# Decoder block: self-attention, cross-attention and slot-routed experts

A Trainium2 kernel in raw Bass, and a series of changes to it. Each change is traced through the code, then its result is given.

The kernel runs a transformer decoder block in stages, each with its own buffers, semaphores and one instruction stream per engine. In `attend_context`, PE, ACT and DVE walk the same steps over 64 batches, with scores for batch n, values for batch n - 2 and the projection for batch n - 3 in one step. Queries and keys are split into high and low parts, stored to DRAM by SP and reloaded in packed form into the two `pack` buffers. One PSUM tensor, `psM`, serves five kinds of PE result in turn, and `take_bank` makes PE wait for the reader of the previous one. Inside a stage, order between engines comes from counted semaphores.

## The inputs

The reference program's inputs, by name, type and shape:

~~~text
x: float32 [64, 128, 128]
ctx_768: float32 [64, 77, 96]
mask_BxS2_bf1: bool [64, 77]
L0_attn_W_qkv: float32 [128, 384]
L0_attn_b_qkv: float32 [384]
L0_attn_W_proj: float32 [128, 128]
L0_attn_b_proj: float32 [128]
L0_xattn_Wq: float32 [128, 128]
L0_xattn_Wk: float32 [96, 128]
L0_xattn_Wv: float32 [96, 128]
L0_xattn_Wo: float32 [128, 128]
L0_ffn_phi_w: float32 [2048, 128]
L0_ffn_phi_b: float32 [2048]
L0_ffn_expert_w: float32 [64, 128, 128]
L0_ffn_expert_b: float32 [64, 128]
~~~

## The kernel

This version passes the check below. Parts that the changes do not touch are left out, as marked.

~~~python
from contextlib import ExitStack
import numpy as np
import concourse.bass as bass
from concourse import mybir
ALU = mybir.AluOpType
ACT = mybir.ActivationFunctionType
X = mybir.AxisListType.X
F32 = mybir.dt.float32
F32R = mybir.dt.float32r
F16 = mybir.dt.float16
BF16 = mybir.dt.bfloat16
U8 = mybir.dt.uint8
B, S, D = 64, 128, 128
TOKENS = B * S
J, JP, CD = 77, 78, 96
HEADS, HD = 16, 8
SCALE = float(HD) ** -0.5
EXPERTS, SLOTS = 64, 32
NP = EXPERTS * SLOTS
MADE = SLOTS // 2
EPS = 1e-5
FILL = float(np.uint32(0x7F7F0000).view(np.float32))
T_01, T_025, T_085, T_095 = (float(np.float32(np.log(p / (1 - p)))) for p in (0.1, 0.25, 0.85, 0.95))
C_IDENT, C_ROW, C_SEL, C_END = 0, 128, 129, 133
def constants():
    k = np.arange(128)
    c = np.zeros((128, C_END), np.float32)
    c[:, C_IDENT:C_ROW] = np.eye(128)
    c[:, C_ROW] = k % 32 == 3
    c[:, C_SEL:C_END] = k[:, None] % 32 == np.arange(4)[None, :]
    return c
def reach(eng, sem, value):
    if not isinstance(value, int) or value > 0:
        eng.wait_ge(sem, value)
class Store:
    def __init__(self, nc, ctx, stage):
        self.nc, self.ctx, self.stage = nc, ctx, stage
    def sb(self, name, shape, dt=F32):
        return self.ctx.enter_context(self.nc.sbuf_tensor(f"{self.stage}_{name}", shape, dt))
    def ps(self, name, shape, dt=F32):
        return self.ctx.enter_context(self.nc.psum_tensor(f"{self.stage}_{name}", shape, dt))
    def sem(self, name):
        return self.ctx.enter_context(self.nc.semaphore(f"{self.stage}_{name}"))
def setup(nc, io, w):
    with ExitStack() as ctx:
        st = Store(nc, ctx, "setup")
        wT = st.sb("wT", [128, 3, 128])
        wproj = st.sb("wproj", [128, 128])
        bqkv = st.sb("bqkv", [128, 3])
        bproj = st.sb("bproj", [1, 128])
        brep = st.sb("brep", [128, 2, 128])
        ones = st.sb("ones", [128, 128])
        warm = st.sb("warm", [128, 1])
# ... lines 54 to 62 left out
        def _(sync):
            for dst, src in loads:
                sync.dma_start(dst[:], src).then_inc(loaded, 16)
            sync.dma_start(w.mask[:], io["mask"]).then_inc(w.mask_loaded, 16)
        @block.scalar
        def _(act):
            for dst, src in cross_loads:
                act.dma_start(dst[:], src).then_inc(cross_loaded, 16)
            act.wait_ge(rep, 1)
            act.activation(warm[:], ones[:, 0:1], ACT.Exp)
        @block.vector
        def _(dve):
            dve.memset(ones[:], 1.0).then_inc(rep, 1)
            dve.memset(w.neg_half[:], -0.5)
            dve.memset(w.eps[:], EPS)
            dve.wait_ge(loaded, 16 * len(loads))
            dve.wait_ge(rep, 1)
            for n, c in enumerate((0, 2)):
                dve.tensor_scalar(brep[:, n, :], ones[:], bqkv[:, c:c + 1], None, ALU.mult).then_inc(rep, 1)
            dve.tensor_copy(w.ident16[:], w.ident)
            dve.tensor_scalar(w.neg_ident[:], w.ident, -1.0, None, ALU.mult)
            dve.wait_ge(cross_loaded, 16 * len(cross_loads))
            dve.tensor_scalar(w.xqs[:], w.xq[:], SCALE, None, ALU.mult)
            dve.wait_ge(folded, 1)
            dve.tensor_copy(w.m[:], pa[:, 0:128])
            dve.tensor_copy(w.w2a[:, 0:128], pa[:, 128:256])
            dve.tensor_copy(w.cvec[:], pb[:, 0:1])
            dve.tensor_copy(w.w2a[:, 128:129], pb[:, 1:2])
            dve.tensor_copy(w.beta[:], pb[:, 2:3])
            dve.tensor_copy(w.b2[:], pb[:, 128:256]).then_inc(evac, 1)
        @block.tensor
        def _(pe):
            pe.wait_ge(loaded, 16 * len(loads))
            pe.wait_ge(rep, 3)
            pe.matmul(pa[:, 0:128], wT[:, 0, :], wT[:, 1, :], start=True, stop=True)
            pe.matmul(pa[:, 128:256], wT[:, 2, :], wproj[:], start=True, stop=True)
            pe.matmul(pb[:, 0:1], wT[:, 1, :], bqkv[:, 0:1], start=True, stop=True)
            pe.matmul(pb[:, 1:2], wT[:, 0, :], bqkv[:, 1:2], start=True, stop=True)
            pe.matmul(pb[:, 2:3], brep[:, 0, :], bqkv[:, 1:2], start=True, stop=True)
            pe.matmul(pb[:, 128:256], brep[:, 1, :], wproj[:], start=True, stop=False)
            pe.matmul(pb[:, 128:256], ones[0:1, :], bproj[:], start=False, stop=True).then_inc(folded, 1)
def attention(nc, io, w):
    GB = 4
    GROUPS = B // GB
    x_in = io["x"].rearrange("(q b s) d -> q s b d", q=4, s=S)
    with ExitStack() as ctx:
# ... lines 109 to 118 left out
        pr = [st.sb(f"pr{i}", [128, 512]) for i in range(2)]
        sums = [st.sb(f"sums{i}", [128, GB]) for i in range(2)]
        pT = [st.sb(f"pT{i}", [128, 512]) for i in range(2)]
        rinv = st.sb("rinv", [128, GB])
        y = [st.sb(f"y{i}", [128, GB, 128]) for i in range(2)]
# ... lines 124 to 131 left out
        V = psV[:, :, 0:258].rearrange("p i (b e) -> p i b e", b=2)
        xT_loaded = [st.sem("xT_loaded0"), st.sem("xT_loaded1")]
        x_loaded = [st.sem(f"x_loaded{q}") for q in range(4)]
        (u_made, v_made, s_made, uT_ready, v_ready, rb_ready, a_ready, f_ready, p_ready, pT_made, pT_ready,
         o_made, mv_ready, rstd_ready, shift_ready, x1_ready, x1T_made, x1T_kept, low_ready, band_done, f2_done,
         mx_done, y_chain, pool_chain) = (
            st.sem(n) for n in ("u_made", "v_made", "s_made", "uT_ready", "v_ready", "rb_ready", "a_ready",
                                "f_ready", "p_ready", "pT_made", "pT_ready", "o_made", "mv_ready",
                                "rstd_ready", "shift_ready", "x1_ready", "x1T_made", "x1T_kept", "low_ready",
# ... lines 141 to 143 left out
        def residual(g):
            return slice(g * 512, (g + 1) * 512)
        def groups(k, lag):
            return [k - lag] if 0 <= k - lag < GROUPS else []
        STEPS = range(GROUPS + 5)
        @block.gpsimd
        def _(pool):
            for q in range(4):
                pool.dma_start(w.xres[:, q * 2048:(q + 1) * 2048].rearrange("s (b d) -> s b d", d=D), x_in[q])\
                    .then_inc(x_loaded[q], 16)
            for k in STEPS:
                for g in groups(k, 1):
                    pool.wait_ge(band_done, 3 * g + 1)
                    pool.tensor_tensor(band[4][:], band[1][:], band[2][:], ALU.add).then_inc(low_ready, 1)
                for g in groups(k, 3):
                    pool.wait_ge(mv_ready, g + 1)
                    pool.tensor_tensor(veps[:], mv[g % 2][:, :, 1], w.eps[:, 0:GB], ALU.add).then_inc(pool_chain, 1)
                    pool.wait_ge(pool_chain, g + 1)
                    reach(pool, x1_ready, g - 1)
                    pool.tensor_tensor(rstd[g % 2][:], veps[:], w.neg_half[:, 0:GB], ALU.pow).then_inc(rstd_ready, 1)
        @block.sync
        def _(sync):
            for g in range(GROUPS):
                reach(sync, s_made, g - 1)
                sync.dma_start(xTg[g % 2][:], io["xT"][:, residual(g)]).then_inc(xT_loaded[g % 2], 16)
                if g == 1:
                    sync.wait_ge(fill_made, 1)
                    sync.dma_start(w.fill_by_batch, w.fills[:]).then_inc(w.fill_stored, 16)
        @block.tensor
        def _(pe):
            for k in STEPS:
                for g in groups(k, 0):
# ... lines 176 to 180 left out
                    for b in range(GB):
                        ins = pe.matmul(V[:, b // 2, b % 2, :], xTg[g % 2][:, b * 128:(b + 1) * 128], w.w2a[:],
                                        start=True, stop=True, skip_group_check=True)
                    ins.then_inc(v_made, 1)
                for g in groups(k, 2):
                    pe.wait_ge(p_ready, g + 1)
# ... lines 187 to 214 left out
        def _(act):
            for k in STEPS:
# ... lines 217 to 226 left out
                for g in groups(k, 2):
                    act.wait_ge(pT_made, g + 1)
                    reach(act, o_made, g - 1)
                    act.copy(pT[g % 2][:], psT[:]).then_inc(pT_ready, 1)
                for g in groups(k, 5):
                    act.wait_ge(x1T_made, g + 1)
                    act.copy(w.x1T[:, residual(g)], psX[:]).then_inc(x1T_kept, 1)
                for g in groups(k, 0):
                    act.wait_ge(rb_ready, g + 1)
# ... lines 236 to 251 left out
        def _(dve):
            dve.wait_ge(w.mask_loaded, 16)
            dve.memset(w.fills[:, J:JP], -FILL)
            dve.tensor_scalar(w.fills[:, 0:J], w.mask[:], 1.0, FILL, ALU.subtract, ALU.mult).then_inc(fill_made, 1)
            for k in STEPS:
                for g in groups(k, 1):
                    dve.wait_ge(a_ready, g + 1)
# ... lines 259 to 263 left out
                for g in groups(k, 0):
                    dve.wait_ge(v_made, g + 1)
                    reach(dve, a_ready, g)
                    dve.tensor_scalar(rb[:].rearrange("p (i b) -> p i b", i=2), V[:, :, :, 128], w.beta[:], SCALE,
                                      ALU.add, ALU.mult).then_inc(rb_ready, 1)
                    reach(dve, o_made, g - 2)
                    dve.tensor_tensor(vp[g % 3][:].rearrange("p (i b) e -> p i b e", i=2), V[:, :, :, 0:128],
                                      w.b2[:].unsqueeze(1).unsqueeze(1).to_broadcast([128, 2, 2, 128]), ALU.add)\
                       .then_inc(v_ready, 1)
                for g in groups(k, 3):
# ... lines 274 to 277 left out
                    reach(dve, mv_ready, g)
                    dve.reciprocal(rinv[:], sums[g % 2][:]).then_inc(y_chain, 1)
                    dve.wait_ge(o_made, g + 1)
                    dve.wait_ge(y_chain, 3 * g + 1)
# ... lines 282 to 317 left out
def attend_context(nc, io, w):
    PAIRS = B // 2
    HW = 4 * JP
    WIDE = 256 + 2 * JP
    with ExitStack() as ctx:
        st = Store(nc, ctx, "cross")
        cg = [st.sb(f"cg{i}", [CD, 2 * JP]) for i in range(2)]
        qk = [st.sb(f"qk{i}", [128, 2, WIDE], F32R) for i in range(2)]
        pack = [st.sb(f"pack{i}", [128, 4, WIDE], F32R) for i in range(2)]
        vd = [st.sb(f"vd{i}", [128, 8, 160]) for i in range(3)]
        od = st.sb("od", [128, 160])
        mx = [st.sb(f"mx{i}", [128, 128], F32R) for i in range(2)]
        pick = st.sb("pick", [128, 4, JP], F32R)
        mT = st.sb("mT", [128, 128], F32R)
        pT = [st.sb(f"pT{i}", [128, 4, 4, 128]) for i in range(2)]
        rs = st.sb("rs", [128, 128])
        oT = [st.sb(f"oT{i}", [128, 128]) for i in range(2)]
# ... lines 335 to 339 left out
        xp = [st.sb(f"xp{i}", [128, 128]) for i in range(2)]
        halves = nc.dram_tensor("cross_halves", (2, 2, 128, WIDE), F32, kind="Internal").ap()
        psS = st.ps("S", [128, 2, 512])
        psP = st.ps("P", [J, 4, 4, 128])
        psO = st.ps("O", [128, 2, 128])
        psM = st.ps("M", [128, 512])
        QUERY, KEY = slice(0, 256), slice(256, WIDE)
        c_loaded = [st.sem("c_loaded0"), st.sem("c_loaded1")]
        stored = [st.sem("stored0"), st.sem("stored1")]
        packed = [st.sem("packed0"), st.sem("packed1")]
        qk_made, high_ready, low_ready, v_made, vd_ready = (
            st.sem(n) for n in ("qk_made", "high_ready", "low_ready", "v_made", "vd_ready"))
        s_made, mx_ready, m_made, mT_ready, t_made, e_ready, av_made, rs_ready, oT_ready = (
            st.sem(n) for n in ("s_made", "mx_ready", "m_made", "mT_ready", "t_made", "e_ready", "av_made", "rs_ready",
                                "oT_ready"))
        pj_made, y_done, st_done, mv_ready, ve_done, rstd_ready, x2_ready, x2_kept, xT_made, xh_ready, xl_ready = (
            st.sem(n) for n in ("pj_made", "y_done", "st_done", "mv_ready", "ve_done", "rstd_ready", "x2_ready",
                                "x2_kept", "xT_made", "xh_ready", "xl_ready"))
        pack_set, consts_set, od_set = st.sem("pack_set"), st.sem("consts_set"), st.sem("od_set")
        block = ctx.enter_context(nc.Block())
        PACKS = 6 * 16
        STEPS = range(-3, B + 3)
        def is_batch(n):
            return 0 <= n < B
        def projected(n):
            return [(n + 3) // 2] if n % 2 == 1 and 0 <= n + 3 < B else []
        def valued(n):
            return [(n + 2) // 2] if n % 2 == 0 and 0 <= n + 2 < B else []
        def blocks(t):
            return t.rearrange("j c (h e) -> j c h e", e=40)[:, :, :, 0:8]
        def tokens(n):
            return slice(n * 128, n * 128 + 128)
        @block.sync
        def _(sync):
            sync.dma_start(w.phi[:], io["phi"].rearrange("(c r) d -> r c d", r=128)).then_inc(w.phi_loaded, 16)
            sync.dma_start(w.bias[:], io["phi_b"]).then_inc(w.phi_loaded, 16)
            def load_context(r):
                reach(sync, v_made, r - 1)
                sync.dma_start(cg[r % 2][:], io["ctxT"][:, r * 2 * JP:(r + 1) * 2 * JP]).then_inc(c_loaded[r % 2], 16)
            load_context(0)
            sync.wait_ge(pack_set, 2)
            sync.wait_ge(w.fill_stored, 16)
            for r in range(PAIRS):
                if r + 1 < PAIRS:
                    load_context(r + 1)
                sync.wait_ge(low_ready, r + 1)
                sync.dma_start(halves[r % 2].rearrange("h p c -> p h c"), qk[r % 2][:].bitcast(F32))\
                    .then_inc(stored[r % 2], 16)
                sync.wait_ge(stored[r % 2], 16 * (r // 2 + 1))
                reach(sync, t_made, 2 * r - 2)
                own = pack[r % 2][:].bitcast(F32)
                fill = w.fill[r:r + 1].unsqueeze(1).to_broadcast([4, 4, 2 * JP])
                sync.dma_start(own[3:128:32, :, KEY], fill).then_inc(packed[r % 2], 16)
                high, low = (halves[r % 2, i].rearrange("(e q) c -> e q c", q=4) for i in range(2))
                for j, cols, src in ((0, slice(0, WIDE), high), (1, QUERY, low), (1, KEY, high), (2, QUERY, high),
                                     (2, KEY, low)):
                    sync.dma_start(own[j:128:4, :, cols], src[:, :, cols]).then_inc(packed[r % 2], 16)
        @block.tensor
        def _(pe):
            held = []
            def take_bank(reader, count):
                for sem, value in held:
                    pe.wait_ge(sem, value)
                held[:] = [(reader, count)]
            def queries_keys(r):
                take_bank(low_ready, r + 1)
                pe.wait_ge(c_loaded[r % 2], 16 * (r // 2 + 1))
                pe.matmul(psM[:, QUERY], w.xqs[:], w.x1T[:, r * 256:(r + 1) * 256], start=True, stop=True)
                pe.matmul(psM[:, KEY], w.xk[:], cg[r % 2][:], start=True, stop=True).then_inc(qk_made, 1)
            def own_values(r):
                take_bank(vd_ready, r + 1)
                for b in range(2):
                    ins = pe.matmul(psM[0:J, b * 128:(b + 1) * 128], cg[r % 2][:, b * JP:b * JP + J], w.xv[:],
                                    start=True, stop=True)
                ins.then_inc(v_made, 1)
            def turn_max(n):
                pe.wait_ge(mx_ready, 2 * n + 2)
                take_bank(mT_ready, n + 1)
                pe.matmul(psM[:, 0:128], mx[n % 2][:], w.neg_ident[:], start=True, stop=True).then_inc(m_made, 1)
            def project(n):
                pe.wait_ge(oT_ready, n + 1)
                take_bank(y_done, n + 1)
                pe.matmul(psM[:, 0:128], oT[n % 2][:], w.xo[:], start=True, stop=True).then_inc(pj_made, 1)
            def turn_x2(n):
                pe.wait_ge(x2_ready, n + 1)
                take_bank(xl_ready, n + 1)
                pe.transpose(psM[:, 0:128], xp[n % 2][:], w.ident).then_inc(xT_made, 1)
            def scores(n, half):
                r, b = n // 2, n % 2
                if n % 2 == 0 and half == 0:
                    pe.wait_ge(packed[r % 2], PACKS * (r // 2 + 1))
                reach(pe, mx_ready, 2 * n + half)
                for q in range(4):
                    for i in range(2):
                        g = 32 * (2 * half + i)
                        row = pack[r % 2][g:g + 32, q, :]
                        ins = pe.matmul(psS[:, i, q * JP:(q + 1) * JP], row[:, b * 128:b * 128 + 128],
                                        row[:, 256 + b * JP:256 + (b + 1) * JP], start=True, stop=True,
                                        skip_group_check=True)
                ins.then_inc(s_made, 1)
            def turned_scores(n):
                r, b = n // 2, n % 2
                reach(pe, e_ready, n)
                for q in range(4):
                    for i in range(4):
                        row = pack[r % 2][32 * i:32 * i + 32, q, :]
                        pe.matmul(psP[:, i, q, :], row[:, 256 + b * JP:256 + b * JP + J], row[:, b * 128:b * 128 + 128],
                                  start=(q == 0), stop=False, skip_group_check=True)
            def shift(n):
                pe.wait_ge(mT_ready, n + 1)
                for q in range(4):
                    for i in range(4):
                        gr = slice(32 * i, 32 * i + 32)
                        ins = pe.matmul(psP[:, i, q, :], pick[gr, q, 0:J], mT[gr, :], start=False, stop=True,
                                        skip_group_check=True)
                ins.then_inc(t_made, 1)
            def values(n, part):
                if part == 0:
                    pe.wait_ge(vd_ready, n // 2 + 1)
                    pe.wait_ge(e_ready, n + 1)
                    reach(pe, oT_ready, n)
                for i in range(2 * part, 2 * part + 2):
                    for q in range(4):
                        pe.matmul(psO[32 * q:32 * q + 32, 0, :], vd[n // 2 % 3][:, 4 * (n % 2) + q, 32 * i:32 * i + 32],
                                  pT[n % 2][:, i, q, :], start=(i == 0), stop=(i == 3), skip_group_check=True)
            def sums(n, part):
                for i in range(2 * part, 2 * part + 2):
                    for q in range(4):
                        ins = pe.matmul(psO[32 * q:32 * q + 32, 1, :], od[:, 32 * i:32 * i + 32], pT[n % 2][:, i, q, :],
                                        start=(i == 0), stop=(i == 3), skip_group_check=True)
                if part == 1:
                    ins.then_inc(av_made, 1)
            for n in STEPS:
                if n == 0:
                    pe.wait_ge(consts_set, 1)
                if n == 2:
                    pe.wait_ge(od_set, 4)
                if is_batch(n):
                    scores(n, 0)
                if is_batch(n - 2):
                    values(n - 2, 0)
                if is_batch(n - 3):
                    project(n - 3)
                if is_batch(n):
                    scores(n, 1)
                if is_batch(n - 2):
                    values(n - 2, 1)
                for r in projected(n):
                    queries_keys(r)
                for r in valued(n):
                    own_values(r)
                if is_batch(n - 2):
                    sums(n - 2, 0)
                if is_batch(n):
                    turn_max(n)
                    turned_scores(n)
                if is_batch(n - 2):
                    sums(n - 2, 1)
                if is_batch(n - 3):
                    turn_x2(n - 3)
                if is_batch(n):
                    shift(n)
        @block.scalar
        def _(act):
            def exponentials(n):
                act.wait_ge(t_made, n + 1)
                reach(act, av_made, n - 1)
                for half in range(2):
                    hs = slice(2 * half, 2 * half + 2)
                    ins = act.activation(pT[n % 2][0:J, hs, :, :], psP[:, hs, :, :], ACT.Exp)
                ins.then_inc(e_ready, 1)
            for n in STEPS:
                if n == 1:
                    act.wait_ge(od_set, 4)
                if is_batch(n - 1):
                    exponentials(n - 1)
                for r in projected(n):
                    act.wait_ge(qk_made, r + 1)
                    reach(act, stored[r % 2], 16 * (r // 2))
                    act.copy(qk[r % 2][:, 0, :], psM[:, 0:WIDE]).then_inc(high_ready, 1)
                for r in valued(n):
                    act.wait_ge(v_made, r + 1)
                    act.wait_ge(consts_set, 1)
                    reach(act, av_made, 2 * r - 4)
                    act.copy(blocks(vd[r % 3][0:J]), psM[0:J, 0:256].rearrange("j (c h e) -> j c h e", c=8, h=4))\
                        .then_inc(vd_ready, 1)
                if is_batch(n):
                    act.wait_ge(m_made, n + 1)
                    reach(act, t_made, n)
                    act.copy(mT[:], psM[:, 0:128]).then_inc(mT_ready, 1)
                if is_batch(n - 3):
                    act.wait_ge(xT_made, n - 2)
                    act.copy(w.xh[:, tokens(n - 3)], psM[:, 0:128]).then_inc(xh_ready, 1)
        @block.vector
        def _(dve):
            for i in range(2):
                dve.tensor_copy(pack[i][:, :, QUERY], w.fill_row.unsqueeze(2).to_broadcast([128, 4, 256]))
                dve.memset(pack[i][:, :, KEY].bitcast(F32), 0.0).then_inc(pack_set, 1)
            for i in range(2):
                dve.memset(xp[i][:, 127:128], 1.0)
                dve.memset(mx[i][:].bitcast(F32), 0.0)
            for i in range(3):
                dve.memset(vd[i][:], 0.0)
            dve.tensor_copy(pick[:], w.sel.unsqueeze(2).to_broadcast([128, 4, JP])).then_inc(consts_set, 1)
            def split_low(r):
                dve.wait_ge(high_ready, r + 1)
                dve.tensor_tensor(qk[r % 2][:, 1, :], psM[:, 0:WIDE], qk[r % 2][:, 0, :], ALU.subtract)\
                    .then_inc(low_ready, 1)
            def peak(n, half):
                dve.wait_ge(s_made, 2 * n + half + 1)
                if half == 0:
                    reach(dve, m_made, n - 1)
                dve.tensor_reduce(mx[n % 2][:].rearrange("t (g i) -> t g i", i=32)[:, 2 * half:2 * half + 2, 0:4],
                                  psS[:, :, 0:HW].rearrange("p i (h t) -> p i h t", h=4), X, ALU.max)\
                    .then_inc(mx_ready, 1)
            def add_residual(n):
                dve.wait_ge(pj_made, n + 1)
                reach(dve, x2_kept, n - 1)
                dve.tensor_tensor(y[n % 2][:], psM[:, 0:128], w.xres[:, tokens(n)], ALU.add).then_inc(y_done, 1)
                dve.wait_ge(y_done, n + 1)
                dve.bn_stats(stats[:], y[n % 2][:]).then_inc(st_done, 1)
            def aggregate(n):
                dve.wait_ge(st_done, n + 1)
                dve.memset(w.scratch[:], 0.0)
                dve.bn_aggr(mv[n % 2][:], stats[:]).then_inc(mv_ready, 1)
# ... lines 565 to 569 left out
            def invert_sums(n):
                dve.wait_ge(av_made, n + 1)
                reach(dve, oT_ready, n)
                dve.reciprocal(rs[:], psO[:, 1, :]).then_inc(rs_ready, 1)
            def low_part(n):
                dve.wait_ge(xh_ready, n + 1)
                dve.tensor_tensor(w.xl[:, tokens(n)], psM[:, 0:128], w.xh[:, tokens(n)], ALU.subtract)\
                    .then_inc(xl_ready, 1)
            def divide(n):
                dve.wait_ge(rs_ready, n + 1)
                reach(dve, pj_made, n - 1)
                dve.tensor_tensor(oT[n % 2][:], psO[:, 0, :], rs[:], ALU.mult).then_inc(oT_ready, 1)
            for n in STEPS:
                if is_batch(n):
                    peak(n, 0)
                if is_batch(n - 3):
                    add_residual(n - 3)
                if is_batch(n):
                    peak(n, 1)
                if is_batch(n - 3):
                    aggregate(n - 3)
                for r in projected(n):
                    split_low(r)
                if is_batch(n - 3):
                    normalise(n - 3)
                if is_batch(n - 2):
                    invert_sums(n - 2)
                    divide(n - 2)
                if is_batch(n - 3):
                    low_part(n - 3)
        @block.gpsimd
        def _(pool):
            pool.memset(od[:], 0.0).then_inc(od_set, 1)
            pool.wait_ge(od_set, 1)
            pool.memset(blocks(od[0:J].unsqueeze(1)), 1.0).then_inc(od_set, 1)
            for i in range(2):
                pool.wait_ge(od_set, i + 2)
                pool.memset(pT[i][64:128], 0.0).then_inc(od_set, 1)
            pool.wait_ge(od_set, 4)
            for n in range(B):
                pool.wait_ge(mv_ready, n + 1)
                pool.tensor_tensor(veps[:], mv[n % 2][:, 1:2], w.eps[:, 0:1], ALU.add).then_inc(ve_done, 1)
                pool.wait_ge(ve_done, n + 1)
                reach(pool, x2_kept, n - 1)
                pool.tensor_tensor(rstd[n % 2][:], veps[:], w.neg_half[:, 0:1], ALU.pow).then_inc(rstd_ready, 1)
                pool.wait_ge(rstd_ready, n + 1)
                pool.tensor_scalar(w.xres[:, tokens(n)], y[n % 2][:], mv[n % 2][:, 0:1], rstd[n % 2][:],
                                   ALU.subtract, ALU.mult).then_inc(x2_kept, 1)
def prepare_slots(nc, w):
    with ExitStack() as ctx:
        st = Store(nc, ctx, "prep")
        diff = st.sb("diff", [128, 16, 128])
        psW = st.ps("W", [128, NP])
        diff_done, w_made, wh_done = (st.sem(n) for n in ("diff_done", "w_made", "wh_done"))
        block = ctx.enter_context(nc.Block())
        def by_slot(t, c):
            return t[:].rearrange("d (p n) -> d n p", n=EXPERTS)[:, 16 * c:16 * c + 16, :]
        def by_expert(t, c):
            return t[:, c * 512:(c + 1) * 512].rearrange("d (n p) -> d n p", n=16)[:, :, 0:MADE]
        @block.vector
        def _(dve):
            dve.wait_ge(w.phi_loaded, 32)
            dve.tensor_copy(diff[:, :, 127], w.bias[:])
            for c in range(4):
                p = slice(4 * c, 4 * c + 4)
                dve.tensor_tensor(diff[:, p, 0:127], w.phi[:, p, 0:127], w.phi[:, p, 127:128].to_broadcast([128, 4, 127]),
                                  ALU.subtract).then_inc(diff_done, 1)
            for c in range(4):
                b = slice(c * 512, (c + 1) * 512)
                dve.wait_ge(wh_done, c + 1)
                dve.tensor_tensor(w.w1l[:, b], psW[:, b], w.w1h[:, b], ALU.subtract)
                dve.tensor_tensor(by_slot(w.w2l, c), by_expert(psW, c), by_slot(w.w2h, c), ALU.subtract)
        @block.tensor
        def _(pe):
            for c in range(16):
                pe.wait_ge(diff_done, c // 4 + 1)
                ins = pe.transpose(psW[:, c * 128:(c + 1) * 128], diff[:, c, :], w.ident)
                if c % 4 == 3:
                    ins.then_inc(w_made, 1)
        @block.scalar
        def _(act):
            for c in range(4):
                b = slice(c * 512, (c + 1) * 512)
                act.wait_ge(w_made, c + 1)
                act.copy(w.w1h[:, b], psW[:, b])
                act.copy(by_slot(w.w2h, c), by_expert(psW, c)).then_inc(wh_done, 1)
def gather_slots(nc, io, w, psX):
    TILES = TOKENS // 128
    UNITS = 2 * TILES
    KEEPS = 3
    with ExitStack() as ctx:
# ... lines 661 to 673 left out
        (l_made, low_max, mx_ready, kept, shifted, e_ready, sum_done, rinv_ready, d_ready, d_read, dh_ready, dl_ready,
         x_made) = (
            st.sem(n) for n in ("l_made", "low_max", "mx_ready", "kept", "shifted", "e_ready", "sum_done", "rinv_ready",
                                "d_ready", "d_read", "dh_ready", "dl_ready", "x_made"))
        stored = [st.sem(f"stored{i}") for i in range(KEEPS)]
        block = ctx.enter_context(nc.Block())
        def units(k, lag):
            return [k - lag] if 0 <= k - lag < UNITS else []
        def rows(u):
            return slice(u // 2 * 128, u // 2 * 128 + 128)
        ORDER = range(UNITS + 4)
        @block.sync
        def _(sync):
            sync.dma_start(w.we[:], io["expert_w"].rearrange("n d h -> d n h")).then_inc(w.we_loaded, 16)
            sync.dma_start(w.beT[:], io["expert_bT"]).then_inc(w.be_loaded, 16)
            for u in range(UNITS):
                sync.wait_ge(kept, 2 * u + 2)
                sync.dma_start(w.kept[rows(u), u % 2], keep[u % KEEPS][:]).then_inc(stored[u % KEEPS], 16)
            for i in range(KEEPS):
                sync.wait_ge(stored[i], 16 * len(range(i, UNITS, KEEPS)))
        @block.tensor
        def _(pe):
# ... lines 696 to 724 left out
        def _(act):
# ... lines 726 to 728 left out
            for k in ORDER:
# ... lines 730 to 741 left out
                for u in units(k, 2):
                    t, j = u // 2, u % 2
                    if j == 0:
                        reach(act, x_made, u - 2)
                        act.copy(x2h[t % 2][:], w.xres[:, rows(u)]).then_inc(x2h_ready, 1)
                    act.wait_ge(d_ready, u + 1)
                    reach(act, x_made, u - 1)
                    act.copy(dh[j][:], dd[u % 4][:, 0, :]).then_inc(dh_ready, 1)
        @block.vector
        def _(dve):
            for k in ORDER:
                for u in units(k, 0):
                    by_expert = psL[u % 2][:].rearrange("p i (n s) -> p i n s", n=16)
                    dve.wait_ge(l_made, u + 1)
                    reach(dve, shifted, u - 1)
                    dve.tensor_reduce(mx[u % 2][:, 0, :], by_expert[:, 0], X, ALU.max).then_inc(low_max, 1)
                    dve.wait_ge(kept, 2 * u + 1)
                    dve.tensor_reduce(mx[u % 2][:, 1, :], by_expert[:, 1], X, ALU.max).then_inc(mx_ready, 1)
                for u in units(k, 1):
                    dve.wait_ge(e_ready, u + 1)
                    reach(dve, rinv_ready, u - 1)
                    dve.tensor_reduce(rsum[u % 2][:].rearrange("p (i n) -> p i n", i=2), e[u % 2][:], X, ALU.add)\
                        .then_inc(sum_done, 1)
                    dve.wait_ge(sum_done, u + 1)
                    reach(dve, d_ready, u - 1)
                    dve.reciprocal(rinv[u % 2][:], rsum[u % 2][:]).then_inc(rinv_ready, 1)
                for u in units(k, 2):
                    t = u // 2
                    if u % 2 == 0:
                        dve.wait_ge(x2h_ready, t + 1)
                        reach(dve, x_made, u - 2)
                        dve.tensor_tensor(x2l[t % 2][:], w.xres[:, rows(u)], x2h[t % 2][:], ALU.subtract)\
                            .then_inc(x2l_ready, 1)
        @block.gpsimd
        def _(pool):
            for k in ORDER:
                for u in units(k, 3):
                    pool.wait_ge(dh_ready, u + 1)
                    reach(pool, x_made, u - 1)
                    pool.tensor_tensor(dl[u % 2][:], dd[u % 4][:, 0, :], dh[u % 2][:], ALU.subtract).then_inc(dl_ready, 1)
                for u in units(k, 1):
                    pool.wait_ge(rinv_ready, u + 1)
                    reach(pool, d_read, u - 3)
                    reach(pool, dl_ready, u - 3)
                    pool.tensor_tensor(
                        dd[u % 4][:].rearrange("p i (n s) -> p i n s", n=16), e[u % 2][:],
                        rinv[u % 2][:].rearrange("p (i n) -> p i n", i=2).unsqueeze(3).to_broadcast([128, 2, 16, 32]),
                        ALU.mult).then_inc(d_ready, 1)
def run_experts(nc, w, psX):
    with ExitStack() as ctx:
# ... lines 792 to 809 left out
        PARTS = [range(4 * c, 4 * c + 4) for c in range(4)]
        @block.vector
        def _(dve):
            for c in range(4):
                dve.tensor_scalar(xt[:, c, :], psX[:, c, :], 65000.0, -33000.0, ALU.min, ALU.max).then_inc(xt_ready, 1)
            def statistics(c):
                dve.wait_ge(t_made, c + 1)
                for k in PARTS[c]:
                    ins = dve.bn_stats(stats[:, k, :], psT[:, k, :])
# ... lines 819 to 843 left out
        def _(pool):
            for c in range(4):
                p = slice(4 * c, 4 * c + 4)
                pool.wait_ge(mv_ready, c + 1)
                pool.tensor_tensor(veps[:, p], mv[:, p, 1], w.eps[:, p], ALU.add).then_inc(ve_done, 1)
                pool.wait_ge(ve_done, c + 1)
                pool.tensor_tensor(rstd[:, p], veps[:, p], w.neg_half[:, p], ALU.pow).then_inc(rstd_ready, 1)
        @block.tensor
        def _(pe):
# ... lines 853 to 868 left out
            for c in range(4):
                pe.wait_ge(xt_ready, c + 1)
                for k in PARTS[c]:
                    ins = pe.transpose(psT[:, k, :], xt[:, c, k % 4 * 128:(k % 4 + 1) * 128], w.ident)
                ins.then_inc(t_made, 1)
            pe.wait_ge(w.we_loaded, 16)
            for c in range(4):
# ... lines 876 to 889 left out
        def _(act):
            def keep_products(c):
                act.wait_ge(y_made, c + 1)
                act.copy(y[:, 4 * c:4 * c + 4, :], psY[:, c, :].rearrange("s (k h) -> s k h", k=4)).then_inc(y_ready, 1)
            for c in range(4):
                p = slice(4 * c, 4 * c + 4)
                act.wait_ge(n_ready, c + 1)
                act.activation(z[:, p, :], n[:, p, :], ACT.Tanh).then_inc(z_ready, 1)
                act.wait_ge(zT_made, c + 1)
                act.copy(zT[:, c, :], psT[:, p, :].rearrange("d k s -> d (k s)")).then_inc(zT_ready, 1)
                if c > 1:
                    keep_products(c - 2)
            keep_products(2)
            keep_products(3)
            for c in range(4):
                act.wait_ge(yk_made, c + 1)
                act.copy(w.yk[:, 4 * c:4 * c + 4, :], psT[:, 4 * c:4 * c + 4, :])
def mix_slots(nc, w, out):
    TILES = TOKENS // 128
    UNITS = 2 * TILES
    READS = 3
    with ExitStack() as ctx:
# ... lines 912 to 939 left out
        block = ctx.enter_context(nc.Block())
        def units(k, lag):
            return [k - lag] if 0 <= k - lag < UNITS else []
        def tiles(k, lag):
            return [(k - lag) // 2] if (k - lag) % 2 == 0 and 0 <= k - lag < UNITS else []
        ORDER = range(UNITS + 9)
        @block.sync
        def _(sync):
            def load(t):
                reach(sync, less_ready, t - READS + 1)
                sync.dma_start(read[t % READS][:], w.kept[t * 128:(t + 1) * 128]).then_inc(loaded[t % READS], 16)
            for t in range(READS - 1):
                load(t)
            for t in range(TILES + 4):
                if t + READS - 1 < TILES:
                    load(t + READS - 1)
                if t >= 4 and t % 2 == 0:
                    p = (t - 4) // 2
                    sync.wait_ge(res_ready, 2 * p + 2)
                    sync.dma_start(out[p * 256:(p + 1) * 256, :].rearrange("(b s) d -> s b d", b=2), res[p % 2][:])\
                        .then_inc(stored[p % 2], 16)
            for i in range(2):
                sync.wait_ge(stored[i], 16 * (TILES // 4))
        @block.tensor
        def _(pe):
# ... lines 965 to 996 left out
        def _(act):
            for k in ORDER:
                for u in units(k, 3):
                    act.wait_ge(cT_made, u + 1)
                    reach(act, cT_read, u - 1)
                    act.copy(cT[u % 2][:], psT[:]).then_inc(cT_ready, 1)
                for t in tiles(k, 1):
                    reach(act, c_ready, 2 * t - 1)
                    act.wait_ge(shifted, t + 1)
                    act.activation(e[0][:].rearrange("t p n -> t (p n)"),
                                   psL[t % 2][:].rearrange("t i x -> t (i x)"), ACT.Exp).then_inc(e_ready, 1)
                    reach(act, c_ready, 2 * t)
                    act.wait_ge(less_ready, t + 1)
                    act.activation(e[1][:].rearrange("t p (i n) -> t i p n", i=2), less[t % 2][:], ACT.Exp)\
                        .then_inc(e_ready, 1)
                for t in tiles(k, 8):
                    act.wait_ge(shift_ready, t + 1)
                    if t >= 4:
                        act.wait_ge(stored[t // 2 % 2], 16 * (t // 4))
                    act.activation(res[t // 2 % 2][:, t % 2, :], y[t % 2][:], ACT.Identity, bias=shift[t % 2][:],
                                   scale=rstd[t % 2][:]).then_inc(res_ready, 1)
        @block.vector
        def _(dve):
            def invert_sums(u):
                dve.wait_ge(e_ready, u + 1)
                dve.tensor_reduce(sums[u % 2][:], e[u % 2][:], X, ALU.add).then_inc(sum_done, 1)
                dve.wait_ge(sum_done, u + 1)
                reach(dve, c_ready, u - 1)
                dve.reciprocal(rinv[u % 2][:], sums[u % 2][:]).then_inc(rinv_ready, 1)
            for k in ORDER:
                for t in tiles(k, 2):
                    invert_sums(2 * t + 1)
                for t in tiles(k, 0):
# ... lines 1030 to 1036 left out
                    dve.tensor_reduce(high[t % 2][:], read[t % READS][:].rearrange("t i p n -> t p i n"),
                                      mybir.AxisListType.XY, ALU.max).then_inc(high_ready, 1)
                for t in tiles(k, 7):
                    dve.wait_ge(cT_read, 2 * t + 2)
# ... lines 1041 to 1051 left out
        def _(pool):
            def divide(u):
                pool.wait_ge(rinv_ready, u + 1)
                reach(pool, cT_made, u - 1)
                pool.tensor_tensor(cc[u % 2][:], e[u % 2][:],
                                   rinv[u % 2][:].unsqueeze(2).to_broadcast([128, 16, EXPERTS]), ALU.mult)\
                    .then_inc(c_ready, 1)
            for k in ORDER:
# ... lines 1060 to 1062 left out
                for t in tiles(k, 1):
                    pool.wait_ge(high_ready, t + 1)
                    reach(pool, e_ready, 2 * t - 2)
                    pool.tensor_tensor(less[t % 2][:], read[t % READS][:],
# ... lines 1067 to 1079 left out
def decoder_block(nc, io, out):
    with ExitStack() as ctx:
# ... lines 1082 to 1099 left out
        with ExitStack() as first:
# ... lines 1101 to 1107 left out
            fill = nc.dram_tensor("kept_fill", (B, JP), F32, kind="Internal").ap()
# ... lines 1109 to 1113 left out
        w.kept = nc.dram_tensor("kept_logits", (TOKENS, 2, SLOTS - MADE, 32), F32, kind="Internal").ap()
# ... lines 1115 to 1127 left out
def kernel(**inputs):
# ... lines 1129 to 1146 left out
    for name, a in host.items():
        a = np.ascontiguousarray(a)
        arrays[f"in_{name}"] = a
        io[name] = nc.dram_tensor(f"in_{name}", a.shape, mybir.dt.from_np(a.dtype), kind="ExternalInput").ap()
    out = nc.dram_tensor("out_0", (TOKENS, D), F32, kind="ExternalOutput").ap()
# ... lines 1152 to 1155 left out
~~~

## The check

Each version is built for the chip and then run in the instruction-level simulator with its race detector on. The run must end, and the outputs must be finite and agree with the reference within bounds. A version can fail by a data race (a PSUM bank conflict among them), a semaphore race, a deadlock, NaN or inf, wrong values, a read of memory that it has not written, or a refusal by the build. The simulator fills memory that was never written with NaN and refuses most reads of bytes that still belong to an earlier tile.

## Change 1, to the kernel above

~~~diff
--- before.py
+++ after.py
@@ -358,13 +358,9 @@
         pack_set, consts_set, od_set = st.sem("pack_set"), st.sem("consts_set"), st.sem("od_set")
         block = ctx.enter_context(nc.Block())
         PACKS = 6 * 16
-        STEPS = range(-3, B + 3)
+        STEPS = range(-2, B + 3)
         def is_batch(n):
             return 0 <= n < B
-        def projected(n):
-            return [(n + 3) // 2] if n % 2 == 1 and 0 <= n + 3 < B else []
-        def valued(n):
-            return [(n + 2) // 2] if n % 2 == 0 and 0 <= n + 2 < B else []
         def blocks(t):
             return t.rearrange("j c (h e) -> j c h e", e=40)[:, :, :, 0:8]
         def tokens(n):
@@ -382,14 +378,14 @@
             for r in range(PAIRS):
                 if r + 1 < PAIRS:
                     load_context(r + 1)
+                reach(sync, t_made, 2 * r - 2)
+                own = pack[r % 2][:].bitcast(F32)
+                fill = w.fill[r:r + 1].unsqueeze(1).to_broadcast([4, 4, 2 * JP])
+                sync.dma_start(own[3:128:32, :, KEY], fill).then_inc(packed[r % 2], 16)
                 sync.wait_ge(low_ready, r + 1)
                 sync.dma_start(halves[r % 2].rearrange("h p c -> p h c"), qk[r % 2][:].bitcast(F32))\
                     .then_inc(stored[r % 2], 16)
                 sync.wait_ge(stored[r % 2], 16 * (r // 2 + 1))
-                reach(sync, t_made, 2 * r - 2)
-                own = pack[r % 2][:].bitcast(F32)
-                fill = w.fill[r:r + 1].unsqueeze(1).to_broadcast([4, 4, 2 * JP])
-                sync.dma_start(own[3:128:32, :, KEY], fill).then_inc(packed[r % 2], 16)
                 high, low = (halves[r % 2, i].rearrange("(e q) c -> e q c", q=4) for i in range(2))
                 for j, cols, src in ((0, slice(0, WIDE), high), (1, QUERY, low), (1, KEY, high), (2, QUERY, high),
                                      (2, KEY, low)):
@@ -462,13 +458,12 @@
                     for q in range(4):
                         pe.matmul(psO[32 * q:32 * q + 32, 0, :], vd[n // 2 % 3][:, 4 * (n % 2) + q, 32 * i:32 * i + 32],
                                   pT[n % 2][:, i, q, :], start=(i == 0), stop=(i == 3), skip_group_check=True)
-            def sums(n, part):
-                for i in range(2 * part, 2 * part + 2):
+            def sums(n):
+                for i in range(4):
                     for q in range(4):
                         ins = pe.matmul(psO[32 * q:32 * q + 32, 1, :], od[:, 32 * i:32 * i + 32], pT[n % 2][:, i, q, :],
                                         start=(i == 0), stop=(i == 3), skip_group_check=True)
-                if part == 1:
-                    ins.then_inc(av_made, 1)
+                ins.then_inc(av_made, 1)
             for n in STEPS:
                 if n == 0:
                     pe.wait_ge(consts_set, 1)
@@ -476,25 +471,24 @@
                     pe.wait_ge(od_set, 4)
                 if is_batch(n):
                     scores(n, 0)
+                if is_batch(n - 3):
+                    project(n - 3)
                 if is_batch(n - 2):
                     values(n - 2, 0)
-                if is_batch(n - 3):
-                    project(n - 3)
                 if is_batch(n):
                     scores(n, 1)
                 if is_batch(n - 2):
                     values(n - 2, 1)
-                for r in projected(n):
-                    queries_keys(r)
-                for r in valued(n):
-                    own_values(r)
+                if is_batch(n + 2):
+                    if n % 2 == 0:
+                        queries_keys(n // 2 + 1)
+                    else:
+                        own_values(n // 2 + 1)
                 if is_batch(n - 2):
-                    sums(n - 2, 0)
+                    sums(n - 2)
                 if is_batch(n):
                     turn_max(n)
                     turned_scores(n)
-                if is_batch(n - 2):
-                    sums(n - 2, 1)
                 if is_batch(n - 3):
                     turn_x2(n - 3)
                 if is_batch(n):
@@ -513,16 +507,18 @@
                     act.wait_ge(od_set, 4)
                 if is_batch(n - 1):
                     exponentials(n - 1)
-                for r in projected(n):
-                    act.wait_ge(qk_made, r + 1)
-                    reach(act, stored[r % 2], 16 * (r // 2))
-                    act.copy(qk[r % 2][:, 0, :], psM[:, 0:WIDE]).then_inc(high_ready, 1)
-                for r in valued(n):
-                    act.wait_ge(v_made, r + 1)
-                    act.wait_ge(consts_set, 1)
-                    reach(act, av_made, 2 * r - 4)
-                    act.copy(blocks(vd[r % 3][0:J]), psM[0:J, 0:256].rearrange("j (c h e) -> j c h e", c=8, h=4))\
-                        .then_inc(vd_ready, 1)
+                if is_batch(n + 2):
+                    r = n // 2 + 1
+                    if n % 2 == 0:
+                        act.wait_ge(qk_made, r + 1)
+                        reach(act, stored[r % 2], 16 * (r // 2))
+                        act.copy(qk[r % 2][:, 0, :], psM[:, 0:WIDE]).then_inc(high_ready, 1)
+                    else:
+                        act.wait_ge(v_made, r + 1)
+                        act.wait_ge(consts_set, 1)
+                        reach(act, av_made, 2 * r - 4)
+                        act.copy(blocks(vd[r % 3][0:J]), psM[0:J, 0:256].rearrange("j (c h e) -> j c h e", c=8, h=4))\
+                            .then_inc(vd_ready, 1)
                 if is_batch(n):
                     act.wait_ge(m_made, n + 1)
                     reach(act, t_made, n)
@@ -588,15 +584,16 @@
                     peak(n, 1)
                 if is_batch(n - 3):
                     aggregate(n - 3)
-                for r in projected(n):
-                    split_low(r)
+                if is_batch(n + 2) and n % 2 == 0:
+                    split_low(n // 2 + 1)
                 if is_batch(n - 3):
                     normalise(n - 3)
                 if is_batch(n - 2):
                     invert_sums(n - 2)
-                    divide(n - 2)
                 if is_batch(n - 3):
                     low_part(n - 3)
+                if is_batch(n - 2):
+                    divide(n - 2)
         @block.gpsimd
         def _(pool):
             pool.memset(od[:], 0.0).then_inc(od_set, 1)
~~~

The change moves `queries_keys` and `own_values` to even and odd steps two ahead, merges `sums`, reorders `project` and `divide`, and issues the fill DMA before the `low_ready` wait. Two things are to be checked: whether every `take_bank` wait on `psM` is met by copies that ACT and DVE reach in their new order, and whether `t_made` at 2r - 2 covers all reads of `pack[r % 2]` before the fill.

In step n PE claims `psM` for `project(n - 3)`, then `queries_keys(n // 2 + 1)` on even n or `own_values(n // 2 + 1)` on odd n, then `turn_max(n)`, then `turn_x2(n - 3)`. On DVE, `add_residual(n - 3)`, `split_low(n // 2 + 1)` and `low_part(n - 3)` stand in step n in that order. The two `peak` calls ahead of `split_low` need scores that PE issues before `queries_keys`. ACT copies the high half or the values, then `mT`, then `w.xh`, matching PE. `divide(n - 2)`, now last, is first needed in step n + 1. Each claim's reader is therefore reached before PE must have it.

`pack[r % 2]` last held pair r - 2, batches 2r - 4 and 2r - 3. `shift(2r - 3)` brings `t_made` to 2r - 2, behind that batch's `scores` and `turned_scores`, and the Trainium skill's TensorE page has matmuls complete in program order. All reads precede the fill. That count comes from PE step 2r - 3, ahead of `queries_keys(r)` in step 2r - 2, so waiting for it before `low_ready` closes no circle.

Verdict: it passes the check.

Result: the version passed the check.

## Change 2, to the kernel above

~~~diff
--- before.py
+++ after.py
@@ -588,15 +588,16 @@
                     peak(n, 1)
                 if is_batch(n - 3):
                     aggregate(n - 3)
-                for r in projected(n):
-                    split_low(r)
+                if is_batch(n + 2) and n % 2 == 0:
+                    split_low(n // 2 + 1)
                 if is_batch(n - 3):
                     normalise(n - 3)
                 if is_batch(n - 2):
                     invert_sums(n - 2)
-                    divide(n - 2)
                 if is_batch(n - 3):
                     low_part(n - 3)
+                if is_batch(n - 2):
+                    divide(n - 2)
         @block.gpsimd
         def _(pool):
             pool.memset(od[:], 0.0).then_inc(od_set, 1)
~~~

In the vector engine's loop, `split_low` is called on even steps with index `n // 2 + 1`, and `divide` moves behind `low_part`. Two things are to be checked: whether DVE reaches each `split_low` without first waiting on scores that PE issues only after that `low_ready` count, and whether `low_part` can finish without needing the `oT_ready` of the `divide` now behind it.

PE and ACT still follow `projected`, so `queries_keys(r)` runs at the odd step 2r - 3. DVE now runs `split_low(r)` at step 2r - 2, behind both `peak` calls of that step. Pair 1 gets through: its bank is claimed next by `own_values(1)` in step 0, after both halves of `scores` for batch 0.

In step 1, `queries_keys(2)` leaves `low_ready` 3 in `held`, and `turn_max(1)` waits for it in `take_bank` within the same step. DVE's step 1 holds no `split_low`, so DVE goes on to step 2 and waits in `peak(2, 0)` for `s_made` at 5. Batches 0 and 1 have given 4, and the fifth comes from `scores(2, 0)`, behind `turn_max(1)` on PE. PE waits for DVE's `split_low(2)`, which stands behind a wait for PE.

`low_part(n - 3)` needs `xh_ready` n - 2, fed through `turn_x2(n - 3)`. The waits for `divide(n - 2)`'s `oT_ready` stand in step n + 1, so that swap closes no circle. It first matters at step 3, which neither engine reaches: the kernel deadlocks.

Verdict: it deadlocks.

Result: the version deadlocked.

~~~text
DeadlockException: Deadlock detected!
simulate(): machine quiescent with 49 timeline(s) still parked — deadlock:
  core 0 I-11173: parked on SemWait { wait: SyncWait { sync_type: semaphore, id: 164, ant_name: Some("cross_mv_ready"), wait_mode: sem_ge_imm, wait_value: Some(1), wait_reg: None }, receive_overhead_ns: 35 }
  core 0 I-11175: parked on DeviceAcquire { device: Engine { engine: Pool, component: WAIT_STAGE }, role: OTHER, parts: DeviceParts { mask: 65535, mode: 0 } }
  core 0 I-11177: parked on DeviceAcquire { device: Engine { engine: Pool, component: WAIT_STAGE }, role: OTHER, parts: DeviceParts { mask: 65535, mode: 0 } }
  core 0 I-11179: parked on DeviceAcquire { device: Engine { engine: Pool, component: WAIT_STAGE }, role: OTHER, parts: DeviceParts { mask: 65535, mode: 0 } }
[cut]
~~~

## Change 3, on top of change 1

~~~diff
--- before.py
+++ after.py
@@ -21,6 +21,7 @@
 EPS = 1e-5
 FILL = float(np.uint32(0x7F7F0000).view(np.float32))
 T_01, T_025, T_085, T_095 = (float(np.float32(np.log(p / (1 - p)))) for p in (0.1, 0.25, 0.85, 0.95))
+ROWS = range(0, 128, 32)
 C_IDENT, C_ROW, C_SEL, C_END = 0, 128, 129, 133
 def constants():
     k = np.arange(128)
@@ -29,6 +30,32 @@
     c[:, C_ROW] = k % 32 == 3
     c[:, C_SEL:C_END] = k[:, None] % 32 == np.arange(4)[None, :]
     return c
+class Item:
+    def __init__(self, i, c):
+        self.known = isinstance(i, int)
+        self.par = c % 2
+        self.half = i + c // 2
+        self.n = i * 2 + c
+    def __sub__(self, s):
+        return Item(self.half, self.par - s)
+    def __add__(self, s):
+        return Item(self.half, self.par + s)
+    def within(self, n):
+        return not self.known or 0 <= self.n < n
+    def after(self, per, c):
+        return self.n * per + c
+    def turn(self, per, c):
+        return self.half * per + c
+def steps(eng, n, lag, step, ahead=0, unroll=4):
+    lo = (lag + 3) // 2
+    hi = lo + (n - ahead - 2 * lo) // unroll * (unroll // 2)
+    for k in range(2 * lo):
+        step(Item(k // 2, k % 2))
+    with eng.Fori(0, (hi - lo) // (unroll // 2)) as i:
+        for c in range(unroll):
+            step(Item(i * (unroll // 2) + lo, c))
+    for k in range(2 * hi, n + lag):
+        step(Item(k // 2, k % 2))
 def reach(eng, sem, value):
     if not isinstance(value, int) or value > 0:
         eng.wait_ge(sem, value)
@@ -468,7 +495,7 @@
                 if n == 0:
                     pe.wait_ge(consts_set, 1)
                 if n == 2:
-                    pe.wait_ge(od_set, 4)
+                    pe.wait_ge(od_set, 2)
                 if is_batch(n):
                     scores(n, 0)
                 if is_batch(n - 3):
~~~

The change adds `ROWS`, `Item` and `steps`, uncalled in the code shown, and lowers the tensor engine's wait on `od_set` at step 2 from 4 to 2. Two things are to be checked: whether `e_ready` orders the pool's memsets of `pT[i][64:128]` before `values` and `sums` read those rows, and whether `od_set` at 2 means that both writes of `od` have finished.

The pool engine's memsets of `pT[i][64:128]` bring `od_set` to 3 and 4. ACT has `act.wait_ge(od_set, 4)` at n == 1, directly ahead of `exponentials(0)`, and every later `exponentials` follows it on ACT's queue. Each one ends with `ins.then_inc(e_ready, 1)`. `values(n, 0)` waits for `e_ready` at n + 1 before its first matmul reads `pT[n % 2]` over all 128 partitions, and `sums(n)` stands behind it on PE. The chain from pool's fourth increment through ACT to `e_ready` therefore orders the zeroed rows before both readers, without PE's own count of 4.

`od` is written twice: `pool.memset(od[:], 0.0)` gives increment 1, and the memset of `blocks(od[0:J].unsqueeze(1))` gives increment 2 after `pool.wait_ge(od_set, 1)`. The memset of `pT[0]`, the next to increment, is issued only after `pool.wait_ge(od_set, 2)`, so no other instruction can supply the second count. At 2 both writes of `od` are finished, and `sums` reads complete data.

Verdict: it passes the check.

Result: the version passed the check.
